# A change to a kernel

A Trainium2 kernel in raw Bass. Each change is traced through the code before it is run; then its result is given, and at the end why.

## The inputs

From the reference program:

~~~python
kernel_name = 'mk_macaron_d1_jaxref_r8_1f7e15'
_drawn_inputs = setup_inputs
def setup_inputs(seed: int=0):
    np.random.seed(seed)
    _w = jnp.asarray
    def _L0_attn_setup():
        import jax, jax.numpy as jnp
        import numpy as np
        from math import log2, floor
        HEADS = 16
        DIM_HEAD = 64
        SCALE = DIM_HEAD ** (-0.5)
        def _get_slopes(heads):
            def pow2_slopes(n):
                start = 2 ** (-2 ** (-(log2(n) - 3)))
                return [start * start ** i for i in range(n)]
            if log2(heads).is_integer():
                return pow2_slopes(heads)
            c = 2 ** floor(log2(heads))
            return pow2_slopes(c) + pow2_slopes(2 * c)[0::2][:heads - c]
        key = jax.random.key(seed)
        k1, k2, k3 = jax.random.split(key, 3)
        b, n, dim = (2, 256, 128)
        inner = HEADS * DIM_HEAD
        x = jax.random.normal(k1, (b, n, dim), dtype=jnp.float32)
        w_qkv = jax.random.normal(k2, (dim, 3 * inner), dtype=jnp.float32) * dim ** (-0.5)
        w_out = jax.random.normal(k3, (inner, dim), dtype=jnp.float32) * inner ** (-0.5)
        b_out = jnp.zeros((dim,), dtype=jnp.float32)
        return {'x': x, 'w_qkv': w_qkv, 'w_out': w_out, 'b_out': b_out}
    _L0_attn_in = _L0_attn_setup()
    def _L0_ffn_setup():
        import jax, jax.numpy as jnp
        import numpy as np
        import math
        BETA = 0.9
        THRESHOLD = 1.0
        NUM_STEPS = 5
        ALPHA = 2.0
        @jax.custom_vjp
        def spike_fn(u):
            return (u > 0).astype(u.dtype)
        def _spike_fwd(u):
            return (spike_fn(u), u)
        def _spike_bwd(u, g):
            s = jnp.pi / 2.0 * ALPHA * u
            return (g * (ALPHA / 2.0) / (1.0 + s * s),)
        spike_fn.defvjp(_spike_fwd, _spike_bwd)
        key = jax.random.key(seed)
        k1, k2, k3 = jax.random.split(key, 3)
        n_embd = 128
        x = jax.random.normal(k1, (4, 256, n_embd), dtype=jnp.float32)
        W_fc = jax.random.normal(k2, (4 * n_embd, n_embd), dtype=jnp.float32) / math.sqrt(n_embd)
        W_proj = jax.random.normal(k3, (n_embd, 4 * n_embd), dtype=jnp.float32) / math.sqrt(4 * n_embd)
        return {'x': x, 'W_fc': W_fc, 'W_proj': W_proj}
    _L0_ffn_in = _L0_ffn_setup()
    _d = {'L0_attn_x': _L0_attn_in['x'], 'L0_attn_w_qkv': _L0_attn_in['w_qkv'], 'L0_attn_w_out': _L0_attn_in['w_out'], 'L0_attn_b_out': _L0_attn_in['b_out'], 'L0_ffn_W_fc': _L0_ffn_in['W_fc'], 'L0_ffn_W_proj': _L0_ffn_in['W_proj']}
    _x0 = _d['L0_attn_x']
    _d['L0_attn_x'] = jax.random.normal(jax.random.fold_in(jax.random.key(seed), 1), (16, 512, 128), dtype=_x0.dtype)
    del _x0
    return _d
def setup_inputs(seed=0):
    import zlib
    import numpy as np
    out = dict(_drawn_inputs(seed))
    spreads = {'L0_attn_b_out': (0.0, 0.1)}
    factors = {}
    for name, (base, spread) in spreads.items():
        noise = np.random.default_rng([zlib.crc32(name.encode()), seed]).standard_normal(out[name].shape)
        drawn = base * np.exp(spread * noise) if base else spread * noise
        out[name] = jnp.asarray(drawn.astype(out[name].dtype))
    for name, factor in factors.items():
        out[name] = (out[name] * factor).astype(out[name].dtype)
    return out
~~~

## The kernel

This version passes the check below. Parts that the changes do not touch are left out, as marked.

~~~python
from contextlib import ExitStack
import concourse.bass as bass
from concourse import mybir
ALU = mybir.AluOpType
ACT = mybir.ActivationFunctionType
F32 = mybir.dt.float32
F32R = mybir.dt.float32r
P = 128
B, N, C = 16, 512, 128
HEADS, DH = 16, 64
F = 4 * C
NT = N // P
FC = F // P
PAIRS = HEADS // 2
# ... lines 15 to 17 left out
BETA, THRESHOLD, STEPS = 0.9, 1.0, 5
SLOPES = [2.0 ** (-0.5 * (h + 1)) for h in range(HEADS)]
MASKED = 3.0e38
# ... lines 21 to 32 stand in the diff
        for hh, jj in runs:
# ... lines 34 to 48 stand in the diff
        def sb(name, shape, dt=F32):
            return ctx.enter_context(nc.sbuf_tensor(name, shape, dt))
        def sem(name):
            return ctx.enter_context(nc.semaphore(name))
        banks = [ctx.enter_context(nc.psum_tensor(f"bank{i}", [P, 512], F32)) for i in range(8)]
        score_bank, turn_bank, pv_bank, side_bank = banks[0:3], banks[3:5], banks[5], banks[6:8]
# ... lines 55 to 61 stand in the diff
        wv_hi = sb("wv_hi", [P, INNER], F32R)
        wv_lo = sb("wv_lo", [P, INNER], F32R)
        wo = sb("wo", [P, PAIRS, C])
        wfc_hi = sb("wfc_hi", [P, F], F32R)
        wfc_lo = sb("wfc_lo", [P, F], F32R)
        wproj = sb("wproj", [P, FC, C])
        bias = sb("bias", [P, C])
        x_in = sb("x_in", [P, 2, NT, C])
        x1b = sb("x1b", [P, 2, NT, C])
# ... lines 71 to 77 stand in the diff
        rstd = sb("rstd", [P, 3, NT])
        xf_hi = sb("xf_hi", [P, N], F32R)
        xf_lo = sb("xf_lo", [P, N], F32R)
        xa_hi = sb("xa_hi", [P, 2, N], F32R)
        xa_lo = sb("xa_lo", [P, 2, N], F32R)
        relu = sb("relu", [P, 2, N])
        hid = sb("hid", [P, FC, N])
        ysb = sb("ysb", [P, N])
        negmem = sb("negmem", [P, N])
        drive = sb("drive", [P, N])
        spikes = sb("spikes", [P, N])
        g_hi = sb("g_hi", [P, 2, 2, N], F32R)
        g_lo = sb("g_lo", [P, 2, 2, N], F32R)
        vals = sb("vals", [P, 2, NT, 4 * DH])
        negsc = sb("negsc", [P, 3, N])
        negmax = sb("negmax", [P, 2, 8])
        sums = sb("sums", [P, 2, 8])
# ... lines 95 to 104 stand in the diff
        s_const, s_const0, s_dist0, s_wT, s_wTcopied = sem("s_const"), sem("s_const0"), sem("s_dist0"), sem("s_wT"), sem("s_wTcopied")
        s_a, s_acopied, s_split, s_alibi = sem("s_a"), sem("s_acopied"), sem("s_split"), sem("s_alibi")
        s_scores, s_biased, s_exp, s_rsum, s_norm = (sem(n) for n in ("s_scores", "s_biased", "s_exp", "s_rsum", "s_norm"))
        s_turned, s_turned_out, s_pv, s_att = (sem(n) for n in ("s_turned", "s_turned_out", "s_pv", "s_att"))
        s_g, s_ghi, s_glo, s_v, s_vals = (sem(n) for n in ("s_g", "s_ghi", "s_glo", "s_v", "s_vals"))
        s_fc, s_relu, s_hid, s_y, s_ysb, s_spk = (
            {w: sem(f"{n}{w}") for w in (1, 3)} for n in ("s_fc", "s_relu", "s_hid", "s_y", "s_ysb", "s_spk"))
        s_stats, s_mv, s_ve, s_rstd, s_xn, s_xT, s_xhi, s_xlo = (
            {w: sem(f"{n}{w}") for w in (1, 2, 3)}
            for n in ("s_stats", "s_mv", "s_ve", "s_rstd", "s_xn", "s_xT", "s_xhi", "s_xlo"))
        s_out, s_x1, s_x1b, s_x2, s_x3 = (sem(n) for n in ("s_out", "s_x1", "s_x1b", "s_x2", "s_x3"))
        def wait(eng, semaphore, value):
            if not isinstance(value, int) or value > 0:
                eng.wait_ge(semaphore, value)
        def tile_no(b, p, k):
            return b * (PAIRS * BEATS) + (p * BEATS + k + 1)
        def turn_no(b, p, t):
            return b * (PAIRS * len(TRUNS)) + (p * len(TRUNS) + t + 1)
        def pair_no(b, p):
            return b * PAIRS + (p + 1)
        def g_no(b, p, h):
            return b * HEADS + (2 * p + h + 1)
        def v_no(b, q, i):
            return b * PAIRS + (2 * q + i + 1)
        def before(b, p, back):
            return (b, p - back) if p >= back else (b - 1, p - back + PAIRS)
        def exists(b, p):
            return not isinstance(b, int) or (0 <= b < B)
        def freed(kind, i, b, s):
            if kind == "g":
                return s_glo, g_no(b, (s + 1) % PAIRS, i)
            if kind == "v":
                return s_vals, v_no(b, s // 2, i)
            if kind in ("t1", "t2", "t3"):
                return s_xlo[int(kind[1])], b + 1
# ... lines 140 to 156 stand in the diff
                slot(0, s, 0, (0, 1))
            with eng.Fori(1, B - 1, 2) as b:
                for ahead in range(2):
                    for s in range(PAIRS):
                        slot(b + ahead, s, (1 + ahead) % 2, (-1, 0, 1))
            for s in range(PAIRS):
                slot(B - 1, s, (B - 1) % 2, (-1, 0))
            tail()
        def side_at(s, k, offsets):
            return [(n, kind, i, off) for n, (ss, kk, kind, i, off) in enumerate(SIDE)
# ... lines 167 to 169 left out
        def _(sp):
            xt = x.rearrange("b (t p) c -> b p t c", p=P)
            ot = out.rearrange("b (t p) c -> b p t c", p=P)
            def load_x(b, par):
                wait(sp, s_x1, b - 1)
                sp.dma_start(x_in[:, par, :, :], xt[b] if isinstance(b, int) else
                             xt[bass.ds(b, 1)].rearrange("b p t c -> (b p) t c")).then_inc(s_xin[par], 16)
            def store_x(b):
                wait(sp, s_x3, b + 1)
                sp.dma_start(ot[b] if isinstance(b, int) else
                             ot[bass.ds(b, 1)].rearrange("b p t c -> (b p) t c"), x3[:, :, :]).then_inc(s_stored, 16)
            load_x(0, 0)
            sp.dma_start(fc_raw.rearrange("p (t c) -> p t c", c=C), w_fc.rearrange("(t p) c -> p t c", p=P)).then_inc(s_w, 16)
            sp.dma_start(proj_raw, w_proj).then_inc(s_w, 16)
            sp.dma_start(w_raw, w_qkv).then_inc(s_w, 16)
# ... lines 185 to 197 stand in the diff
            def product3(dst, w_hi, w_lo, m_hi, m_lo):
                pe.matmul(dst, w_hi, m_hi, start=True, stop=False)
                pe.matmul(dst, w_hi, m_lo, start=False, stop=False)
# ... lines 201 to 208 stand in the diff
                dst = score_bank[k % 3][:, 0:width * len(TILES[k])]
                rows = slice(i * P, (i + 1) * P)
                if len(TILES[k]) == 1:
                    hi, lo = g_hi[:, p % 2, heads.start, 0:width], g_lo[:, p % 2, heads.start, 0:width]
                else:
                    hi, lo = g_hi[:, p % 2, heads, 0:width], g_lo[:, p % 2, heads, 0:width]
# ... lines 215 to 221 stand in the diff
                wait(pe, s_turned_out, prev)
                col = 0
                for h, j in TRUNS[t]:
                    for i in range(j, NT):
                        mm = pe.transpose(turn_bank[n % 2][:, col:col + P],
# ... lines 227 to 237 stand in the diff
                    t, col = tiles[h]
# ... lines 239 to 246 stand in the diff
                    pe.wait_ge(s_xlo[2], b + 1)
                head = 2 * p + h
                product3(dst, a_hi[:, head, :], a_lo[:, head, :], xa_hi[:, par, :], xa_lo[:, par, :]).then_inc(s_g, 1)
            def v_tile(dst, q, i, par):
                for n in range(2):
                    rows = slice((2 * i + n) * P, (2 * i + n + 1) * P)
                    cols = slice(q * 4 * DH, (q + 1) * 4 * DH)
                    mm = product3(dst[:, n * 4 * DH:(n + 1) * 4 * DH], xa_hi[:, par, rows], xa_lo[:, par, rows],
                                  wv_hi[:, cols], wv_lo[:, cols])
                mm.then_inc(s_v, 1)
# ... lines 257 to 282 stand in the diff
                    wait(pe, *last)
                dst = side_bank[n % 2][:, :]
                b, par = b + off, (par + off) % 2
                if kind == "g":
                    g_tile(dst, b, (s + 1) % PAIRS, i, par)
                elif kind == "v":
                    v_tile(dst, s // 2, i, par)
                elif kind in ("t1", "t2", "t3"):
                    norm_turn(dst, int(kind[1]), b)
# ... lines 292 to 307 stand in the diff
                    for n, kind, i, off in side_at(s, k, offsets):
                        side(n, kind, i, off, b, s, par, last_user(n, b, offsets))
            def chain(b, names):
                tiles = [(n, s, kind, i) for n, (s, _, kind, i, off) in enumerate(SIDE) if kind in names]
                users = {}
                for n, s, kind, i in tiles:
                    side(n, kind, i, 0, b, s, b % 2, users.get(n % 2))
                    users[n % 2] = freed(kind, i, b, s)
                return users
            def head():
                pe.wait_ge(s_const, 2)
                pe.wait_ge(s_w, 16 * 5)
                for m in range(2 * PAIRS):
                    mm = pe.transpose(banks[m // 4][:, (m % 4) * P:(m % 4 + 1) * P], w_raw[:, m * P:(m + 1) * P], ident[:, :])
                    if m % 4 == 3:
                        mm.then_inc(s_wT, 1)
                for m in range(FC):
                    mm = pe.transpose(banks[4][:, m * P:(m + 1) * P], fc_raw[:, m * P:(m + 1) * P], ident[:, :])
                mm.then_inc(s_wT, 1)
                for m in range(FC):
                    mm = pe.transpose(banks[5][:, m * P:(m + 1) * P], proj_raw[:, m * P:(m + 1) * P], ident[:, :])
                mm.then_inc(s_wT, 1)
                pe.wait_ge(s_wTcopied, 4)
                for odd in range(2):
                    for m in range(PAIRS):
                        rows = slice(odd * DH, (odd + 1) * DH)
                        mm = pe.matmul(banks[(6, 0)[odd] + m // 4][:, (m % 4) * P:(m % 4 + 1) * P],
                                       w_qkT[rows, 1, m, :], w_qkT[rows, 0, m, :], start=True, stop=True)
                        if m % 4 == 3:
                            mm.then_inc(s_a, 1)
                pe.wait_ge(s_acopied, 4)
                pe.wait_ge(s_wTcopied, 6)
                users = chain(0, ("t1", "fc1", "y1", "t2"))
                for h in range(2):
                    n = len(SIDE) - 2 + h
                    side(n, "g", h, 0, 0, PAIRS - 1, 0, users.get(n % 2))
            def tail():
                for s in range(2):
# ... lines 346 to 353 stand in the diff
                dve.wait_ge(s_scores, tile_no(b, p, k))
            def bias_max(b, p, k):
                col = 0
                for h, i in TILES[k]:
                    ins = dve.tensor_tensor_reduce(negsc[:, k % 3, col:col + WIDTH[i]], score_bank[k % 3][:, col:col + WIDTH[i]],
                                                   alibi[:, 2 * p + h, N - WIDTH[i]:N], 1.0, MASKED, ALU.add, ALU.min,
                                                   negmax[:, p % 2, SEG[h, i]:SEG[h, i] + 1])
                    col += WIDTH[i]
                ins.then_inc(s_biased, 1)
            def recip(b, p, k):
# ... lines 364 to 374 stand in the diff
                ins.then_inc(s_stats[w], 1)
            def aggregate(w, b):
                for t in range(NT):
                    ins = dve.bn_aggr(meanvar[:, w - 1, t, :], stats[:, w - 1, t, :])
# ... lines 379 to 410 stand in the diff
                                         in1=src, op0=ALU.mult, op1=ALU.add).then_inc(done, 1)
            def finish1(b, par):
                add_spikes(x1[:, :, :], x_in[:, par, :, :], 1, b, s_x1)
            def stats2(b, par):
                dve.wait_ge(s_x1, b + 1)
                stats_of(2, x1, b)
# ... lines 417 to 429 stand in the diff
                add_spikes(x3[:, :, :], x2[:, :, :], 3, b, s_x3)
            def low_half(n, kind, i, b, s, par):
                src = side_bank[n % 2][:, :]
                if kind == "g":
                    p = (s + 1) % PAIRS
# ... lines 435 to 480 stand in the diff
                        if at == (s, k) and off in offsets:
                            dve.wait_ge(s_stats[w], b + off + 1)
                    if exists(b, s):
                        bias_wait(b, s, k)
                    last = (b, s, k - 2) if k >= 2 else (*before(b, s, 1), BEATS + k - 2)
                    if exists(*last[:2]):
                        recip(*last)
                    if exists(b, s):
                        bias_max(b, s, k)
# ... lines 490 to 502 stand in the diff
                    dve.wait_ge(s_wT, m + 1)
                    dve.tensor_copy(qkT[:, m * 512:(m + 1) * 512], banks[m][:, :]).then_inc(s_wTcopied, 1)
# ... lines 505 to 507 left out
                dve.tensor_tensor(wfc_lo[:, :], banks[4][:, :], wfc_hi[:, :].bitcast(F32), ALU.subtract).then_inc(s_wTcopied, 1)
                dve.wait_ge(s_wT, 6)
                dve.tensor_copy(wproj[:, :, :].rearrange("p t c -> p (t c)"), banks[5][:, :]).then_inc(s_wTcopied, 1)
                for odd in range(2):
                    for half in range(2):
                        n = 2 * odd + half
                        dve.wait_ge(s_a, n + 1)
                        src = banks[(6, 0)[odd] + half][:, :].rearrange("p (m c) -> p m c", c=C)
                        heads = slice(8 * half + odd, 8 * half + odd + 7, 2)
                        dve.tensor_scalar(a_hi[:, heads, :], src, -SCALE, None, ALU.mult).then_inc(s_split, 1)
                        dve.wait_ge(s_split, n + 2)
                        dve.scalar_tensor_tensor(out=a_lo[:, heads, :], in0=src, scalar=-SCALE,
                                                 in1=a_hi[:, heads, :].bitcast(F32), op0=ALU.mult,
                                                 op1=ALU.subtract).then_inc(s_acopied, 1)
                dve.tensor_copy(wv_hi[:, :], w_raw[:, 2 * INNER:3 * INNER]).then_inc(s_split, 1)
                dve.wait_ge(s_split, 6)
                dve.tensor_tensor(wv_lo[:, :], w_raw[:, 2 * INNER:3 * INNER], wv_hi[:, :].bitcast(F32),
                                  ALU.subtract).then_inc(s_split, 1)
                dve.wait_ge(s_split, 7)
                dve.wait_ge(s_xin[0], 16)
                stats_of(1, x_in[:, 0, :, :], 0)
                dve.wait_ge(s_stats[1], 1)
# ... lines 530 to 541 stand in the diff
                aggregate(2, 0)
                normalise(2, x1, 0)
                low_half(number("t2"), "t2", 0, 0, 0, 0)
                for h in range(2):
                    low_half(len(SIDE) - 2 + h, "g", h, 0, PAIRS - 1, 0)
                dve.wait_ge(s_alibi, 1)
            def tail():
# ... lines 549 to 562 stand in the diff
        def _(act):
            def exps(b, p, k):
                act.wait_ge(s_biased, tile_no(b, p, k))
                if k == 0:
                    bb, pp = before(b, p, 2)
                    wait(act, s_turned, turn_no(bb, pp, len(TRUNS) - 1))
                col = 0
                for h, i in TILES[k]:
                    seg = SEG[h, i]
                    ins = act.activation(prob[:, p % 2, h, PCOL[i]:PCOL[i] + WIDTH[i]], negsc[:, k % 3, col:col + WIDTH[i]],
                                         ACT.Exp, bias=negmax[:, p % 2, seg:seg + 1], scale=-1.0,
                                         accum_out=sums[:, p % 2, seg:seg + 1])
                    col += WIDTH[i]
                ins.then_inc(s_exp, 1)
            def turned_out(b, p, t):
                act.wait_ge(s_turned, turn_no(b, p, t))
                if t == 0:
# ... lines 580 to 591 stand in the diff
                    hi = xa_hi[:, par, :] if w == 2 else xf_hi[:, :]
                    if w == 1:
                        wait(act, s_fc[3], (b - 2) * FC)
                    if w == 3:
                        wait(act, s_fc[1], (b + 2) * FC + FC if not isinstance(b, int) else (min(b + 2, B - 1) + 1) * FC)
                    act.copy(hi, src).then_inc(s_xhi[w], 1)
                elif kind in ("fc1", "fc3"):
                    w = int(kind[2])
                    act.wait_ge(s_fc[w], b * FC + (i + 1))
                    if i >= 2:
                        act.wait_ge(s_hid[w], b * FC + (i - 1))
# ... lines 603 to 614 stand in the diff
                        high_half(n, kind, i, b + off, s, (par + off) % 2)
                    if exists(b, s):
                        exps(b, s, k)
# ... lines 618 to 623 stand in the diff
                        high_half(n, kind, i, b, s, b % 2)
            def head():
                chain(0, ("t1", "fc1", "y1", "t2"))
                for h in range(2):
                    high_half(len(SIDE) - 2 + h, "g", h, 0, PAIRS - 1, 0)
            def tail():
                for s in range(2):
                    slot(B, s, B % 2, ())
                chain(B - 1, ("t3", "fc3", "y3"))
            run(act, slot, head, tail)
        @block.gpsimd
        def _(pool):
            def norm(b, p, k):
                pool.wait_ge(s_rsum, tile_no(b, p, k))
                for h, i in TILES[k]:
                    seg = SEG[h, i]
                    pr = prob[:, p % 2, h, PCOL[i]:PCOL[i] + WIDTH[i]]
                    ins = pool.tensor_tensor(pr, pr, rsum[:, p % 2, seg:seg + 1].to_broadcast([P, WIDTH[i]]), ALU.mult)
                ins.then_inc(s_norm, 1)
            def square(w, i, b, offsets=(1,)):
# ... lines 644 to 652 stand in the diff
                pool.tensor_tensor(vareps[:, w - 1, :], meanvar[:, w - 1, :, 1], eps[:, :], ALU.add).then_inc(s_ve[w], 1)
                pool.wait_ge(s_ve[w], b + 1)
                pool.tensor_tensor(rstd[:, w - 1, :], vareps[:, w - 1, :], minus_half[:, :], ALU.pow).then_inc(s_rstd[w], 1)
            def slot(b, s, par, offsets):
                for k in range(BEATS):
                    last = (b, s, k - 2) if k >= 2 else (*before(b, s, 1), BEATS + k - 2)
                    if exists(*last[:2]):
                        norm(*last)
# ... lines 661 to 672 stand in the diff
                pool.wait_ge(s_const0, 1)
# ... lines 674 to 680 stand in the diff
                for i in range(FC):
                    square(1, i, 0)
                inverse_std(2, 0)
            def tail():
                for s in range(2):
                    slot(B, s, B % 2, ())
                inverse_std(3, B - 1)
                for i in range(FC):
                    square(3, i, B - 1)
# ... lines 690 to 710 left out
~~~

## The check

Each version is built for the chip and then run in the instruction-level simulator with its race detector on. The run must end, and the outputs must be finite and agree with the reference within bounds. A version can fail by a data race, a semaphore race, a deadlock, NaN or inf, wrong values, a read of memory that it has not written, or a refusal by the build. The simulator fills memory that was never written with NaN and refuses most reads of bytes that still belong to an earlier tile.

## Change 1, to the kernel above

~~~diff
--- before.py
+++ after.py
@@ -21,12 +21,17 @@
 TILES = [[(0, 3)], [(1, 3)], [(0, 2)], [(1, 2)], [(0, 1), (1, 1)], [(0, 0), (1, 0)]]
 BEATS = len(TILES)
 SEG = {hi: n for n, hi in enumerate(x for t in TILES for x in t)}
+SEG_TILE = {hi: k for k, t in enumerate(TILES) for hi in t}
 WIDTH = [(i + 1) * P for i in range(NT)]
 PCOL = [sum(WIDTH[i + 1:]) for i in range(NT)]
 PHEAD = sum(WIDTH)
-TRUNS = [[(0, 0)], [(1, 0)], [(0, 1), (0, 3)], [(1, 1), (1, 3)], [(0, 2), (1, 2)]]
-TBEAT = [2, 2, 3, 4, 5]
-PVORDER = [0, 1, 3, 2]
+TRUNS = [[(0, 2), (1, 2)], [(0, 1), (0, 3)], [(1, 1), (1, 3)], [(0, 0)], [(1, 0)]]
+TNEEDS = [max(SEG_TILE[h, i] for h, j in runs for i in range(j, NT)) for runs in TRUNS]
+TBEAT = [1, 2, 3, 4, 5]
+ATTBEAT = 5
+PVBEAT = [1, 2, 3, 4]
+GBEAT_LAST = [4, 5]
+GBEAT = [3, 4]
 def place_of(h, j):
     for t, runs in enumerate(TRUNS):
         col = 0
@@ -34,15 +39,23 @@
             if (hh, jj) == (h, j):
                 return t, col
             col += (NT - jj) * P
+def beats_from(slot, beat, counts):
+    at = [divmod(slot * BEATS + beat + n, BEATS) for n in range(len(counts))]
+    return [x for x, c in zip(at, counts) for _ in range(c)]
 SIDE = sorted(
-    [(s, 3 + h, "g", h, 0 if s < PAIRS - 1 else 1) for s in range(PAIRS) for h in range(2)]
+    [(s, (GBEAT if s < PAIRS - 1 else GBEAT_LAST)[h], "g", h, 0 if s < PAIRS - 1 else 1) for s in range(PAIRS) for h in range(2)]
     + [(s, i, "v", i, 0) for s in range(1, PAIRS, 2) for i in range(2)]
-    + [(1, 2, "t1", 0, 1), (2, 2, "fc1", 0, 1), (2, 3, "fc1", 1, 1), (3, 2, "fc1", 2, 1), (3, 3, "fc1", 3, 1),
-       (4, 1, "y1", 0, 1), (7, 2, "t2", 0, 1)]
-    + [(2, 0, "out", 0, -1), (4, 0, "t3", 0, -1), (4, 3, "fc3", 0, -1), (5, 2, "fc3", 1, -1),
-       (5, 3, "fc3", 2, -1), (6, 0, "fc3", 3, -1), (6, 2, "y3", 0, -1)],
+    + [(0, 4, "t1", 0, 1), (1, 2, "fc1", 0, 1), (1, 3, "fc1", 1, 1), (1, 4, "fc1", 2, 1), (2, 0, "fc1", 3, 1),
+       (2, 3, "y1", 0, 1), (2, 4, "y1", 1, 1), (6, 1, "t2", 0, 1)]
+    + [(2, 1, "out", 0, -1), (2, 2, "out", 1, -1), (3, 2, "out", 2, -1), (3, 3, "out", 3, -1),
+       (4, 3, "t3", 0, -1), (5, 2, "fc3", 0, -1), (5, 3, "fc3", 1, -1), (5, 4, "fc3", 2, -1), (6, 0, "fc3", 3, -1),
+       (6, 2, "y3", 0, -1), (6, 3, "y3", 1, -1)],
     key=lambda x: (x[0], x[1], x[2] == "g"))
-assert len(SIDE) % 2 == 0
+SPIKE1 = beats_from(3, 0, [1] * 14)
+SPIKE3 = beats_from(6, 4, [1, 1, 2, 2, 2, 2, 2, 2])
+LN1 = dict(stats=(0, 0), aggregate=(0, 1), rstd=(0, 1), normalise=(0, 3))
+LN2 = dict(stats=(5, 2), aggregate=(5, 3), rstd=(5, 4), normalise=(6, 0))
+LN3 = dict(stats=(3, 5), aggregate=(4, 0), rstd=(4, 1), normalise=(4, 2))
 def macaron_kernel(nc: bass.Bass, x, w_qkv, w_out, b_out, w_fc, w_proj, out):
     ctx = ExitStack()
     with ctx:
@@ -55,7 +68,6 @@
         ident = sb("ident", [P, P])
         minus_half = sb("minus_half", [P, NT])
         eps = sb("eps", [P, NT])
-        dist = sb("dist", [P, N])
         alibi = sb("alibi", [P, HEADS, N])
         a_hi = sb("a_hi", [P, HEADS, C], F32R)
         a_lo = sb("a_lo", [P, HEADS, C], F32R)
@@ -71,7 +83,7 @@
         x1 = sb("x1", [P, NT, C])
         x2 = sb("x2", [P, NT, C])
         x3 = sb("x3", [P, NT, C])
-        xn = sb("xn", [P, 3, NT, C])
+        xn = sb("xn", [P, 2, NT, C])
         stats = sb("stats", [P, 3, NT, 6])
         meanvar = sb("meanvar", [P, 3, NT, 2])
         vareps = sb("vareps", [P, 3, NT])
@@ -95,10 +107,11 @@
         rsum = sb("rsum", [P, 2, 8])
         prob = sb("prob", [P, 2, 2, PHEAD])
         probT = sb("probT", [P, 2, len(TRUNS), N])
-        attT = sb("attT", [P, PAIRS, N])
+        attT = sb("attT", [P, PAIRS + 2, N])
         w_raw = prob[:, :, :, :].rearrange("p a h n -> p (a h n)")[:, 0:3 * INNER]
         w_qkT = prob[:, :, :, :].rearrange("p a h n -> p (a h n)")[:, 3 * INNER:5 * INNER].rearrange(
             "p (t m c) -> p t m c", t=2, c=C)
+        dist = probT[:, 1, 0, :]
         fc_raw, proj_raw = probT[:, 0, 0, :], probT[:, 0, 1, :]
         s_w, s_stored = sem("s_w"), sem("s_stored")
         s_xin = [sem("s_xin_even"), sem("s_xin_odd")]
@@ -140,17 +153,19 @@
             if kind in ("fc1", "fc3"):
                 return s_relu[int(kind[2])], b * FC + (i + 1)
             if kind in ("y1", "y3"):
-                return s_ysb[int(kind[1])], b + 1
-            return s_x2, b + 1
+                return s_ysb[int(kind[1])], b * 2 + (i + 1)
+            return s_x2, b * NT + (i + 1)
         def last_user(n, b, offsets):
-            m = n - 2
-            while m >= 0 and SIDE[m][4] not in offsets:
-                m -= 2
-            if m >= 0:
+            for m in range(n - 1, -1, -1):
                 s, _, kind, i, off = SIDE[m]
-                return freed(kind, i, b + off, s)
-            s, _, kind, i, off = SIDE[m + len(SIDE)]
+                if m % 2 == n % 2 and off in offsets:
+                    return freed(kind, i, b + off, s)
+            m = len(SIDE) - 1 - (len(SIDE) - 1 - n) % 2
+            s, _, kind, i, off = SIDE[m]
+            assert kind == "g"
             return freed(kind, i, b - 1 + off, s)
+        def att_at(p, par):
+            return PAIRS + p if p < 2 and par else p
         def run(eng, slot, head, tail):
             head()
             for s in range(PAIRS):
@@ -185,13 +200,14 @@
             sp.dma_start(bias[:, :], b_out.rearrange("(a c) -> a c", a=1).to_broadcast([P, C])).then_inc(s_w, 16)
             sp.dma_start(wo[:, :, :], w_out.rearrange("(m p) c -> p m c", p=P)).then_inc(s_w, 16)
             load_x(1, 1)
-            with sp.Fori(0, B // 2 - 1) as i:
-                b = i * 2 + 1
+            load_x(2, 0)
+            with sp.Fori(0, B // 2 - 2) as i:
                 for ahead in range(2):
-                    load_x(b + ahead + 1, ahead % 2)
-                    store_x(b + ahead - 1)
-            store_x(B - 2)
-            store_x(B - 1)
+                    load_x(i * 2 + 3 + ahead, 1 - ahead)
+                    store_x(i * 2 + ahead)
+            load_x(B - 1, 1)
+            for b in range(B - 4, B):
+                store_x(b)
             sp.wait_ge(s_stored, 16 * B)
         @block.tensor
         def _(pe):
@@ -201,8 +217,8 @@
                 return pe.matmul(dst, w_lo, m_hi, start=False, stop=True)
             def scores(b, p, k, par):
                 i = TILES[k][0][1]
-                if k == 0 or k == 1:
-                    pe.wait_ge(s_glo, g_no(b, p, k))
+                if i == NT - 1:
+                    pe.wait_ge(s_glo, g_no(b, p, TILES[k][0][0]))
                 wait(pe, s_biased, tile_no(b, p, k - 3))
                 heads = slice(TILES[k][0][0], TILES[k][-1][0] + 1)
                 width = WIDTH[i]
@@ -215,7 +231,7 @@
                     dst = dst.rearrange("p (h n) -> p h n", h=2)
                 product3(dst, xa_hi[:, par, rows], xa_lo[:, par, rows], hi, lo).then_inc(s_scores, 1)
             def turn(b, p, t):
-                pe.wait_ge(s_norm, tile_no(b, p, BEATS - 1))
+                pe.wait_ge(s_norm, tile_no(b, p, TNEEDS[t]))
                 n = len(TRUNS) * p + t
                 bb, pp = before(b, p, 1)
                 prev = turn_no(b, p, t - 2)
@@ -227,11 +243,10 @@
                                           prob[:, p % 2, h, PCOL[i] + j * P:PCOL[i] + (j + 1) * P], ident[:, :])
                         col += P
                 mm.then_inc(s_turned, 1)
-            def pv(b, p, k):
-                j = PVORDER[k]
+            def pv(b, p, j):
                 tiles = [place_of(h, j) for h in range(2)]
                 pe.wait_ge(s_turned_out, turn_no(b, p, max(t for t, _ in tiles)))
-                if k == 0:
+                if j == 0:
                     pe.wait_ge(s_vals, v_no(b, p // 2, 1))
                     wait(pe, s_att, pair_no(b, p - 1))
                 for h in range(2):
@@ -239,8 +254,8 @@
                     width = (NT - j) * P
                     mm = pe.matmul(pv_bank[h * DH:(h + 1) * DH, j * P:N],
                                    vals[:, (p // 2) % 2, j, (p % 2) * P + h * DH:(p % 2) * P + (h + 1) * DH],
-                                   probT[:, p % 2, t, col:col + width], start=(k == 0), stop=(k == 3))
-                if k == 3:
+                                   probT[:, p % 2, t, col:col + width], start=(j == 0), stop=(j == NT - 1))
+                if j == NT - 1:
                     mm.then_inc(s_pv, 1)
             def g_tile(dst, b, p, h, par):
                 if (p, h) == (0, 0):
@@ -257,26 +272,26 @@
             def norm_turn(dst, w, b):
                 pe.wait_ge(s_xn[w], b + 1)
                 for t in range(NT):
-                    mm = pe.transpose(dst[:, t * P:(t + 1) * P], xn[:, w - 1, t, :], ident[:, :])
+                    mm = pe.transpose(dst[:, t * P:(t + 1) * P], xn[:, w % 2, t, :], ident[:, :])
                 mm.then_inc(s_xT[w], 1)
             def fc_tile(dst, w, i, b):
                 if i == 0:
                     pe.wait_ge(s_xlo[w], b + 1)
                 rows = slice(i * P, (i + 1) * P)
                 product3(dst, wfc_hi[:, rows], wfc_lo[:, rows], xf_hi[:, :], xf_lo[:, :]).then_inc(s_fc[w], 1)
-            def y_tile(dst, w, b):
+            def y_tile(dst, w, half, b):
                 for i in range(FC):
                     pe.wait_ge(s_hid[w], b * FC + (i + 1))
-                    for t in range(NT):
-                        mm = pe.matmul(dst[:, t * C:(t + 1) * C], hid[:, i, t * P:(t + 1) * P], wproj[:, i, :],
+                    for t in range(2):
+                        rows = slice((2 * half + t) * P, (2 * half + t + 1) * P)
+                        mm = pe.matmul(dst[:, t * C:(t + 1) * C], hid[:, i, rows], wproj[:, i, :],
                                        start=(i == 0 and t == 0), stop=(i == FC - 1), skip_group_check=True)
                 mm.then_inc(s_y[w], 1)
-            def out_tile(dst, b):
+            def out_tile(dst, t, b, par):
                 pe.wait_ge(s_att, pair_no(b, PAIRS - 1))
-                for t in range(NT):
-                    for m in range(PAIRS):
-                        mm = pe.matmul(dst[:, t * C:(t + 1) * C], attT[:, m, t * P:(t + 1) * P], wo[:, m, :],
-                                       start=(m == 0), stop=(m == PAIRS - 1))
+                for m in range(PAIRS):
+                    mm = pe.matmul(dst[:, 0:C], attT[:, att_at(m, par), t * P:(t + 1) * P], wo[:, m, :],
+                                   start=(m == 0), stop=(m == PAIRS - 1))
                 mm.then_inc(s_out, 1)
             def side(n, kind, i, off, b, s, par, last):
                 if last:
@@ -292,16 +307,17 @@
                 elif kind in ("fc1", "fc3"):
                     fc_tile(dst, int(kind[2]), i, b)
                 elif kind in ("y1", "y3"):
-                    y_tile(dst, int(kind[1]), b)
+                    y_tile(dst, int(kind[1]), i, b)
                 else:
-                    out_tile(dst, b)
+                    out_tile(dst, i, b, par)
             def slot(b, s, par, offsets):
                 t_of, pv_of = before(b, s, 1), before(b, s, 2)
                 for k in range(BEATS):
                     if exists(b, s):
                         scores(b, s, k, par)
-                    if k < 4 and exists(*pv_of):
-                        pv(*pv_of, k)
+                    for j in range(NT):
+                        if PVBEAT[j] == k and exists(*pv_of):
+                            pv(*pv_of, j)
                     for t in range(len(TRUNS)):
                         if TBEAT[t] == k and exists(*t_of):
                             turn(*t_of, t)
@@ -346,8 +362,6 @@
                     slot(B, s, B % 2, ())
                 chain(B - 1, ("out", "t3", "fc3", "y3"))
             run(pe, slot, head, tail)
-        def beat_of(kind, i):
-            return [(s, k) for s, k, kk, ii, _ in SIDE if (kk, ii) == (kind, i)]
         @block.vector
         def _(dve):
             def bias_wait(b, p, k):
@@ -364,11 +378,6 @@
                 dve.wait_ge(s_exp, tile_no(b, p, k))
                 cols = slice(SEG[TILES[k][0]], SEG[TILES[k][-1]] + 1)
                 dve.reciprocal(rsum[:, p % 2, cols], sums[:, p % 2, cols]).then_inc(s_rsum, 1)
-            def att_out(b, p):
-                dve.wait_ge(s_pv, pair_no(b, p))
-                if p == 0:
-                    wait(dve, s_out, b)
-                dve.tensor_copy(attT[:, p, :], pv_bank[:, :]).then_inc(s_att, 1)
             def stats_of(w, src, b):
                 for t in range(NT):
                     ins = dve.bn_stats(stats[:, w - 1, t, :], src[:, t, :])
@@ -379,32 +388,36 @@
                 ins.then_inc(s_mv[w], 1)
             def normalise(w, src, b):
                 dve.wait_ge(s_rstd[w], b + 1)
-                wait(dve, s_xT[w], b)
+                if w == 2:
+                    wait(dve, s_xT[2], b)
+                elif w == 1:
+                    wait(dve, s_xT[3], b - 2)
+                else:
+                    wait(dve, s_xT[1], min(b + 3, B) if isinstance(b, int) else b + 3)
                 for t in range(NT):
-                    ins = dve.tensor_scalar(xn[:, w - 1, t, :], src[:, t, :], meanvar[:, w - 1, t, 0:1],
+                    ins = dve.tensor_scalar(xn[:, w % 2, t, :], src[:, t, :], meanvar[:, w - 1, t, 0:1],
                                             rstd[:, w - 1, t:t + 1], ALU.subtract, ALU.mult)
                 ins.then_inc(s_xn[w], 1)
             spike_ops = 3 * (STEPS - 1) + 1
-            def spike_round(w, b, r):
-                base = b * spike_ops + 3 * r
-                if r == 0:
-                    dve.wait_ge(s_ysb[w], b + 1)
-                    dve.tensor_scalar(spikes[:, :], ysb[:, :], THRESHOLD, None, ALU.is_gt).then_inc(s_spk[w], 1)
-                    dve.scalar_tensor_tensor(out=drive[:, :], in0=ysb[:, :], scalar=BETA, in1=ysb[:, :],
-                                             op0=ALU.mult, op1=ALU.add).then_inc(s_spk[w], 1)
-                    dve.wait_ge(s_spk[w], base + 2)
-                    dve.scalar_tensor_tensor(out=negmem[:, :], in0=ysb[:, :], scalar=THRESHOLD, in1=drive[:, :],
-                                             op0=ALU.is_gt, op1=ALU.subtract).then_inc(s_spk[w], 1)
-                    return
-                dve.wait_ge(s_spk[w], base)
-                dve.scalar_tensor_tensor(out=spikes[:, :], in0=negmem[:, :], scalar=-THRESHOLD, in1=spikes[:, :],
-                                         op0=ALU.is_lt, op1=ALU.add).then_inc(s_spk[w], 1)
-                if r < STEPS - 1:
-                    dve.scalar_tensor_tensor(out=drive[:, :], in0=negmem[:, :], scalar=-BETA, in1=ysb[:, :],
-                                             op0=ALU.mult, op1=ALU.add).then_inc(s_spk[w], 1)
-                    dve.wait_ge(s_spk[w], base + 2)
-                    dve.scalar_tensor_tensor(out=negmem[:, :], in0=negmem[:, :], scalar=-THRESHOLD, in1=drive[:, :],
-                                             op0=ALU.is_lt, op1=ALU.subtract).then_inc(s_spk[w], 1)
+            def spike_step(w, b, n):
+                base = b * spike_ops
+                if n < 2:
+                    dve.wait_ge(s_ysb[w], b * 2 + 2)
+                else:
+                    dve.wait_ge(s_spk[w], base + (n if n % 3 != 1 else n - 1))
+                mem, sign, fires = (ysb, 1.0, ALU.is_gt) if n < 3 else (negmem, -1.0, ALU.is_lt)
+                if n == 0:
+                    ins = dve.tensor_scalar(spikes[:, :], mem[:, :], THRESHOLD, None, fires)
+                elif n % 3 == 0:
+                    ins = dve.scalar_tensor_tensor(out=spikes[:, :], in0=mem[:, :], scalar=sign * THRESHOLD, in1=spikes[:, :],
+                                                   op0=fires, op1=ALU.add)
+                elif n % 3 == 1:
+                    ins = dve.scalar_tensor_tensor(out=drive[:, :], in0=mem[:, :], scalar=sign * BETA, in1=ysb[:, :],
+                                                   op0=ALU.mult, op1=ALU.add)
+                else:
+                    ins = dve.scalar_tensor_tensor(out=negmem[:, :], in0=mem[:, :], scalar=sign * THRESHOLD, in1=drive[:, :],
+                                                   op0=fires, op1=ALU.subtract)
+                ins.then_inc(s_spk[w], 1)
             def add_spikes(dst, src, w, b, done):
                 dve.wait_ge(s_spk[w], b * spike_ops + spike_ops)
                 dve.scalar_tensor_tensor(out=dst, in0=spikes[:, :].rearrange("p (t c) -> p t c", c=C), scalar=0.5 / STEPS,
@@ -417,13 +430,13 @@
                 for t in range(NT):
                     ins = dve.tensor_tensor(x1b[:, par, t, :], x1[:, t, :], bias[:, :], ALU.add)
                 ins.then_inc(s_x1b, 1)
-            def residual2(n, b, par):
-                dve.wait_ge(s_out, b + 1)
-                dve.wait_ge(s_x1b, b + 1)
-                dve.tensor_tensor(x2[:, :, :], side_bank[n % 2][:, :].rearrange("p (t c) -> p t c", c=C),
-                                  x1b[:, par, :, :], ALU.add).then_inc(s_x2, 1)
+            def residual2(n, t, b, par):
+                dve.wait_ge(s_out, b * NT + (t + 1))
+                if t == 0:
+                    dve.wait_ge(s_x1b, b + 1)
+                dve.tensor_tensor(x2[:, t, :], side_bank[n % 2][:, 0:C], x1b[:, par, t, :], ALU.add).then_inc(s_x2, 1)
             def stats3(b):
-                dve.wait_ge(s_x2, b + 1)
+                dve.wait_ge(s_x2, b * NT + NT)
                 stats_of(3, x2, b)
             def finish3(b):
                 wait(dve, s_stored, b * 16)
@@ -435,46 +448,41 @@
                     dve.wait_ge(s_ghi, g_no(b, p, i))
                     dve.tensor_tensor(g_lo[:, p % 2, i, :], src, g_hi[:, p % 2, i, :].bitcast(F32),
                                       ALU.subtract).then_inc(s_glo, 1)
-                elif kind == "v":
-                    q = s // 2
-                    dve.wait_ge(s_v, v_no(b, q, i))
-                    wait(dve, s_pv, pair_no(b, 2 * q - 3))
-                    dve.tensor_copy(vals[:, q % 2, 2 * i:2 * i + 2, :], src.rearrange("p (t n) -> p t n", t=2)).then_inc(s_vals, 1)
                 elif kind in ("t1", "t2", "t3"):
                     w = int(kind[1])
                     dve.wait_ge(s_xhi[w], b + 1)
                     hi, lo = (xa_hi[:, par, :], xa_lo[:, par, :]) if w == 2 else (xf_hi[:, :], xf_lo[:, :])
                     dve.tensor_tensor(lo, src, hi.bitcast(F32), ALU.subtract).then_inc(s_xlo[w], 1)
                 elif kind == "out":
-                    residual2(n, b, par)
+                    residual2(n, i, b, par)
             def steps(b, s, k, par, offsets):
                 if 1 in offsets:
                     nb, npar = b + 1, 1 - par
-                    if (s, k) == (0, 3):
+                    if (s, k) == LN1["stats"]:
                         dve.wait_ge(s_xin[npar], (nb - npar) * 8 + 16)
                         stats_of(1, x_in[:, npar, :, :], nb)
-                    if (s, k) == (1, 1):
+                    if (s, k) == LN1["normalise"]:
                         normalise(1, x_in[:, npar, :, :], nb)
-                    if (s, k) in SPIKE1:
-                        spike_round(1, nb, SPIKE1.index((s, k)))
-                    if (s, k) == (6, 0):
+                    for n in range(spike_ops):
+                        if (s, k) == SPIKE1[n]:
+                            spike_step(1, nb, n)
+                    if (s, k) == SPIKE1[spike_ops]:
                         finish1(nb, npar)
-                    if (s, k) == (6, 1):
+                    if (s, k) == LN2["stats"]:
                         stats2(nb, npar)
-                    if (s, k) == (7, 1):
+                    if (s, k) == LN2["normalise"]:
                         normalise(2, x1, nb)
                 if -1 in offsets:
-                    if (s, k) == (2, 2):
+                    if (s, k) == LN3["stats"]:
                         stats3(b - 1)
-                    if (s, k) == (3, 0):
+                    if (s, k) == LN3["normalise"]:
                         normalise(3, x2, b - 1)
-                    if (s, k) in SPIKE3:
-                        spike_round(3, b - 1, SPIKE3.index((s, k)))
-                    if (s, k) == (7, 5):
+                    for n in range(spike_ops):
+                        if (s, k) == SPIKE3[n]:
+                            spike_step(3, b - 1, n)
+                    if (s, k) == SPIKE3[spike_ops]:
                         finish3(b - 1)
-            AGGREGATE = [((0, 5), 1, 1), ((2, 4), 3, -1), ((6, 3), 2, 1)]
-            SPIKE1 = [(4, 4), (5, 0), (5, 2), (5, 4), (5, 5)]
-            SPIKE3 = [(6, 5), (7, 0), (7, 2), (7, 3), (7, 4)]
+            AGGREGATE = [(LN1["aggregate"], 1, 1), (LN3["aggregate"], 3, -1), (LN2["aggregate"], 2, 1)]
             def slot(b, s, par, offsets):
                 for k in range(BEATS):
                     for at, w, off in AGGREGATE:
@@ -490,13 +498,11 @@
                     for at, w, off in AGGREGATE:
                         if at == (s, k) and off in offsets:
                             aggregate(w, b + off)
-                    if k == 4 and exists(*before(b, s, 2)):
-                        att_out(*before(b, s, 2))
                     for n, kind, i, off in side_at(s, k - 1, offsets):
                         low_half(n, kind, i, b + off, s, (par + off) % 2)
                     steps(b, s, k, par, offsets)
-            def number(kind):
-                return [n for n, x in enumerate(SIDE) if x[2] == kind][0]
+            def number(kind, i=0):
+                return [n for n, x in enumerate(SIDE) if x[2:4] == (kind, i)][0]
             def head():
                 qkT = w_qkT.rearrange("p t m c -> p (t m c)")
                 for m in range(4):
@@ -530,12 +536,12 @@
                 aggregate(1, 0)
                 dve.wait_ge(s_const, 3)
                 for h in range(HEADS):
-                    ins = dve.tensor_scalar(alibi[:, h, :], dist[:, :], SLOPES[h], None, ALU.mult)
+                    ins = dve.tensor_scalar(alibi[:, h, :], dist, SLOPES[h], None, ALU.mult)
                 ins.then_inc(s_alibi, 1)
                 normalise(1, x_in[:, 0, :, :], 0)
                 low_half(number("t1"), "t1", 0, 0, 0, 0)
-                for r in range(STEPS):
-                    spike_round(1, 0, r)
+                for n in range(spike_ops):
+                    spike_step(1, 0, n)
                 finish1(0, 0)
                 stats2(0, 0)
                 dve.wait_ge(s_stats[2], 1)
@@ -549,14 +555,15 @@
                 for s in range(2):
                     slot(B, s, B % 2, ())
                 b = B - 1
-                low_half(number("out"), "out", 0, b, 0, b % 2)
+                for t in range(NT):
+                    low_half(number("out", t), "out", t, b, 0, b % 2)
                 stats3(b)
                 dve.wait_ge(s_stats[3], b + 1)
                 aggregate(3, b)
                 normalise(3, x2, b)
                 low_half(number("t3"), "t3", 0, b, 0, b % 2)
-                for r in range(STEPS):
-                    spike_round(3, b, r)
+                for n in range(spike_ops):
+                    spike_step(3, b, n)
                 finish3(b)
             run(dve, slot, head, tail)
         @block.scalar
@@ -580,12 +587,22 @@
                     bb, pp = before(b, p, 2)
                     wait(act, s_pv, pair_no(bb, pp))
                 act.copy(probT[:, p % 2, t, :], turn_bank[(len(TRUNS) * p + t) % 2][:, :]).then_inc(s_turned_out, 1)
+            def att_out(b, p, par):
+                act.wait_ge(s_pv, pair_no(b, p))
+                if p == 2:
+                    wait(act, s_out, b * NT)
+                act.copy(attT[:, att_at(p, par), :], pv_bank[:, :]).then_inc(s_att, 1)
             def high_half(n, kind, i, b, s, par):
                 src = side_bank[n % 2][:, :]
                 if kind == "g":
                     p = (s + 1) % PAIRS
                     act.wait_ge(s_g, g_no(b, p, i))
                     act.copy(g_hi[:, p % 2, i, :], src).then_inc(s_ghi, 1)
+                elif kind == "v":
+                    q = s // 2
+                    act.wait_ge(s_v, v_no(b, q, i))
+                    wait(act, s_pv, pair_no(b, 2 * q - 3))
+                    act.copy(vals[:, q % 2, 2 * i:2 * i + 2, :], src.rearrange("p (t n) -> p t n", t=2)).then_inc(s_vals, 1)
                 elif kind in ("t1", "t2", "t3"):
                     w = int(kind[1])
                     act.wait_ge(s_xT[w], b + 1)
@@ -603,12 +620,12 @@
                     act.activation(relu[:, i % 2, :], src, ACT.Relu).then_inc(s_relu[w], 1)
                 elif kind in ("y1", "y3"):
                     w = int(kind[1])
-                    act.wait_ge(s_y[w], b + 1)
+                    act.wait_ge(s_y[w], b * 2 + (i + 1))
                     if w == 1:
                         wait(act, s_x3, b - 2)
                     else:
                         wait(act, s_x1, b + 3 if not isinstance(b, int) else min(b + 3, B))
-                    act.copy(ysb[:, :], src).then_inc(s_ysb[w], 1)
+                    act.copy(ysb[:, i * 2 * C:(i + 1) * 2 * C], src[:, 0:2 * C]).then_inc(s_ysb[w], 1)
             def slot(b, s, par, offsets):
                 for k in range(BEATS):
                     for n, kind, i, off in side_at(s, k - 1, offsets):
@@ -618,6 +635,8 @@
                     for t in range(len(TRUNS)):
                         if TBEAT[t] == k and exists(*before(b, s, 1)):
                             turned_out(*before(b, s, 1), t)
+                    if k == ATTBEAT and exists(*before(b, s, 2)):
+                        att_out(*before(b, s, 2), par if s >= 2 else 1 - par)
             def chain(b, names):
                 for n, (s, _, kind, i, off) in enumerate(SIDE):
                     if kind in names:
@@ -644,9 +663,9 @@
                 pool.wait_ge(s_relu[w], b * FC + (i + 1))
                 if i == 0:
                     if w == 1:
-                        wait(pool, s_y[3], b - 2)
+                        wait(pool, s_y[3], (b - 2) * 2)
                     else:
-                        wait(pool, s_y[1], b + 3 if not isinstance(b, int) else min(b + 3, B))
+                        wait(pool, s_y[1], (b + 3 if not isinstance(b, int) else min(b + 3, B)) * 2)
                 pool.tensor_tensor(hid[:, i, :], relu[:, i % 2, :], relu[:, i % 2, :], ALU.mult).then_inc(s_hid[w], 1)
             def inverse_std(w, b):
                 pool.wait_ge(s_mv[w], b + 1)
@@ -661,12 +680,12 @@
                     for n, kind, i, off in side_at(s, k - 1, offsets):
                         if kind in ("fc1", "fc3"):
                             square(int(kind[2]), i, b + off)
-                    for at, w, off in (((0, 5), 1, 1), ((2, 5), 3, -1), ((6, 4), 2, 1)):
+                    for at, w, off in ((LN1["rstd"], 1, 1), (LN3["rstd"], 3, -1), (LN2["rstd"], 2, 1)):
                         if at == (s, k) and off in offsets:
                             inverse_std(w, b + off)
             def head():
                 pool.memset(ident[:, :], 0.0).then_inc(s_const0, 1)
-                pool.iota(dist[:, :], pattern=[[-1, N]], base=N - P, channel_multiplier=1,
+                pool.iota(dist, pattern=[[-1, N]], base=N - P, channel_multiplier=1,
                           allow_small_or_imprecise_dtypes=True).then_inc(s_dist0, 1)
                 pool.memset(eps[:, :], EPS)
                 pool.memset(minus_half[:, :], -0.5).then_inc(s_const, 1)
@@ -674,7 +693,7 @@
                 pool.affine_select(out=ident[:, :], in_=ident[:, :], compare_op=ALU.not_equal, fill=1.0, base=0,
                                    pattern=[[-1, P]], channel_multiplier=1).then_inc(s_const, 1)
                 pool.wait_ge(s_dist0, 1)
-                pool.affine_select(out=dist[:, :], in_=dist[:, :], compare_op=ALU.is_ge, fill=MASKED, base=N - P,
+                pool.affine_select(out=dist, in_=dist, compare_op=ALU.is_ge, fill=MASKED, base=N - P,
                                    pattern=[[-1, N]], channel_multiplier=1).then_inc(s_const, 1)
                 pool.wait_ge(s_const, 1)
                 inverse_std(1, 0)
~~~

### Trace

Step 1. The diff in order.
- Constants: adds `SEG_TILE`, `TNEEDS`, `ATTBEAT`, `PVBEAT`, `GBEAT`, `GBEAT_LAST`; reorders `TRUNS`, `TBEAT`.
- `SIDE`: g of s=7 goes to beats 4 and 5; y splits into 2 and out into 4; the even-length assert goes. `SPIKE1/3` and `LN1..3` become tables.
- SBUF: `dist` aliases `probT[:, 1, 0, :]`; `xn` 3→2 slots; `attT` 8→10 slots.
- `freed`, `last_user`, `att_at`: thresholds on s_ysb, s_x2, s_glo.
- Sync queue: `load_x(2, 0)` is hoisted and the Fori shortened.
- PE: `scores`, `turn`, `pv`, `norm_turn`, `y_tile`, `out_tile`.
- DVE: `att_out` and v evacuation leave; `normalise` gets new waits; `spike_step` is per instruction; `residual2` is per tile.
- ACT: gains `att_out` and v; ysb is copied in halves.
- Pool: s_y thresholds doubled, rstd beats from the tables, `dist` operand.

Step 2. Space: attT +4096 bytes per partition, xn −2048, dist −2048. Net zero.

Step 3. Turns. Run 0 needs tiles 0,2 and 1,3, so TNEEDS=3; runs 1 and 2 need 4; runs 3 and 4 need 5. Pool norms the previous pair's tile 4 at beat 0 and tile 5 at beat 1, ahead of TBEAT 2 and 4. Run widths: 256+256, 384+128, 512. `pv` j=0 needs runs 3 and 4 of a pair turned one slot earlier, held by `pe.wait_ge(s_turned_out, ...)`. j=0 also covers the full bank width with `start=(j == 0)`, so later j accumulate. This holds.

Step 4. Does the alias of `dist` get overwritten early? `probT[:, 1, 0, :]` is first written by `turned_out` for p=1, t=0. That needs s_turned, s_norm, s_rsum, s_exp and s_biased, and DVE reaches `bias_max` only after `dve.wait_ge(s_alibi, 1)`. fc_raw and proj_raw sit in probT slot 0. No overlap.

Step 5. xn slots: w=1 and w=3 share slot 1. In iteration b, `normalise(1)` for b+1 runs at (0,3) with s_xT[3] >= b-1, covering t3 up to batch b-2, whose write was in iteration b-1. `normalise(3)` for b-1 runs at (4,2) with s_xT[1] >= b+2, covering t1 of b+1 at (0,4). In the tail the value is min(18,16)=16, and t1 totals 16. In iteration 1, norm1(2) has no direct wait on t1(1), but DVE already passed `dve.wait_ge(s_xhi[w], b + 1)` for t1(1), and ACT raised that after s_xT[1]. Ordered.

Step 6. Loads: head issues 0, 1, 2. The Fori has 6 trips, i=0 loading 3 and 4 and storing 0 and 1; i=5 loads 13 and 14 and stores 10 and 11. Then load 15 and stores 12..15. load_x(2) waits s_x1 >= 1, raised in the DVE head. Store 0 needs finish3(0) of iteration 1, and load 4, queued behind it, is first needed in iteration 3. All 16 stores are issued.

Step 7. attT. `att_at` gives p<2 of odd batches slots 8 and 9. For p=2 ACT waits s_out >= b*NT, and the out tiles of b-1 are issued at (2,1)..(3,3), while att_out for p=2 comes in slot 4. In slots 0 and 1 the pair is 6 or 7, which parity does not affect. The pv bank is protected by `wait(pe, s_att, pair_no(b, p - 1))`. Good.

Step 8. SIDE length: 16 g + 8 v + 8 + 11 = 43, odd. Do banks clash? Bank is n%2 by index; the final two entries are g at n=41 (7,4) and n=42 (7,5). For n=0, `m = len(SIDE) - 1 - (len(SIDE) - 1 - n) % 2` gives 42, for n=1 gives 41; both are g with off 1, so the assert holds and the wait is on g of batch b, pair 0. Parity matches the bank, so the odd length is harmless in itself.

Step 9. Who evacuates each side tile? PE issues at `side_at(s, k, offsets)` for k in 0..5. ACT and DVE evacuate with `side_at(s, k - 1, offsets)` inside `for k in range(BEATS)`, that is beats −1..4. Before the change the latest SIDE beat was 4 (g at 3+h), so every entry was reached. Now n=42 is at (7,5). Reaching it needs k=6, while BEATS=6 stops at k=5.

Is there another path? The ACT slot has, per beat, high_half, exps, turned_out, att_out, and then `def chain` follows; the DVE slot ends each beat with `steps(...)` and is followed by `number`. Neither has a post-loop pass. `head` handles the last two entries by index for batch 0 only (`high_half(len(SIDE) - 2 + h, "g", h, 0, PAIRS - 1, 0)`), and `tail` has no g.

The filter line of `side_at` is left out. Could it wrap beat −1 to the previous slot's beat 5? The callers would then pass the new slot: at (b+1, 0), `p = (s + 1) % PAIRS` is 1, not 0, and `b + off` with off=1 is b+2. Such a call would wait for s_g >= g_no(2, 1, 1)=36 at the start of iteration 1, which PE has not produced (18 by then). A filter that folds beat 5 into beat 4 would make PE's own call at beat 4 issue it as well. No filter that leaves PE issuing once makes these callers serve the tile.

Step 10. Count s_glo. Head: 2 (pair 0 of batch 0). Iteration 0, slots 0..6: two each at beats 3 and 4, evacuated at 4 and 5, total 16. Slot 7: h=0 at beat 4 is evacuated at k=5, total 17. h=1 at beat 5: PE runs the matmuls and raises s_g to 18, but no `s_ghi` and no `s_glo` follow. Total stays 17.

Step 11. Consumer: iteration 1, slot 0, beat 1, `scores(1, 0, 1)`: TILES[1] is (1,3), i=3=NT-1, so `pe.wait_ge(s_glo, g_no(b, p, TILES[k][0][0]))` asks g_no(1,0,1) = 16+0+1+1 = 18. The semaphore is at 17. DVE's next g is n=0, issued by PE at (0,3), behind this wait. DVE itself stops at beat 1 on `dve.wait_ge(s_scores, tile_no(1, 0, 1))`, ACT at exps for the same tile on s_biased, and Pool on s_rsum. Nothing can raise s_glo, so PE, DVE, ACT and Pool all stand still.

Step 12. Remaining places. `spike_step`: 13 steps raise s_spk; n%3==1 waits base+n−1, the rest base+n; n<2 waits both ysb halves. SPIKE1 has 14 entries from (3,0) to (5,1), before LN2 stats at (5,2); SPIKE3 ends at (7,5). `y_tile`: only the first matmul of the half has start, so its clear covers the bank and the t=1 group overwrites, as the Trainium skill's PSUM page describes for cleared bits. Pool's doubled s_y values match two increments per batch. v on ACT: s_pv pair 2q−3 is the last reader of vals q%2. Nothing in iteration 0 appears unordered.

Step 13. Weighing. The new waits on xn, attT, probT and x_in close. The unserved side tile at (7,5) is certain on every schedule, and it is met at the first beats of batch 1. The forecast is a hang, with s_glo at 17 against a wait for 18.

Verdict before the run: it deadlocks (chance of passing: 5 in 100).

### Result

The version deadlocked.

~~~text
DeadlockException: Deadlock detected!
simulate(): machine quiescent with 9 timeline(s) still parked — deadlock:
  Core 0: DVE waits for PE, PE waits for DVE.
  The program has branches, so an instruction said to be still to come may never run.
  Core 0: DVE is stuck at I-4479 (RegisterAlu, just before kernel.py:380): s_scores (Sem113) is 49 and must be >= 50. PE I-911 (Matmult, kernel.py:217) adds 1 on each pass of its loop, and PE is stuck in that loop at I-916; 143 more instructions would add to it.
  Core 0: PE is stuck at I-916 (RegisterAlu, just before kernel.py:215): s_glo (Sem124) is 17 and must be >= 18. DVE I-4517 (TensorTensor, kernel.py:449) would add 1, but comes 31 instructions after I-4479, where DVE is stuck; 43 more instructions would add to it.
  Core 0: SP is stuck at I-8605 (FusedRegOps, just before kernel.py:194): s_x3 (Sem167) is 0 and must be >= 1. DVE I-5016 (TensorScalarPtr, kernel.py:423) would add 1, but comes 395 instructions after I-4479, where DVE is stuck; 3 more instructions would add to it.
  Core 0: PL is stuck at I-7915 (TensorTensor, kernel.py:660): s_rsum (Sem116) is 47 and must be >= 48. DVE I-4459 (Reciprocal, kernel.py:380) adds 1 on each pass of its loop, and DVE is stuck in that loop at I-4479; 145 more instructions would add to it.
~~~

## Trying a fix

Steps 9 to 11 found it: `GBEAT_LAST = [4, 5]` puts the last g tile at beat 5, beyond `side_at(s, k - 1, offsets)`. Hence PE at I-916 sees s_glo 17 against 18, and DVE at I-4479 sees s_scores 49 against 50. An evacuable beat is needed.

~~~diff
--- before.py
+++ after.py
@@ -31,5 +31,5 @@
 ATTBEAT = 5
 PVBEAT = [1, 2, 3, 4]
-GBEAT_LAST = [4, 5]
+GBEAT_LAST = [3, 4]
 GBEAT = [3, 4]
 def place_of(h, j):
~~~

Slot 7 now issues its g tiles at beats 3 and 4; ACT and DVE serve them at 4 and 5, so s_glo reaches 18 before batch 1. `SIDE` keeps 43 entries with g at 41 and 42, so banks and head indices stand. t2 at (6, 1) is early enough. The risk is a fault in the off -1 work and the tail, never reached by the failed run; recounted, their thresholds agree. Chance of passing: 87 in 100.

The patched version passed the check.

The pass confirms that s_glo reaches its counts and that the off -1 work and the tail hold in the simulator; the patched version was not run on a chip. The patch cures the fault, for ACT and DVE now really serve the tile. It gives up the later beats of slot 7's g tiles, which leaves `GBEAT_LAST` equal to `GBEAT`; the rest of the change stays.

## Why change 1 failed

The rule is that a side tile needs a trip of the consumers' loop one beat after PE issues it; it comes from the code, where the `k - 1` calls end with `range(BEATS)`. Before the change the latest side beat was 4, from `3 + h`, which protected these lines. A chip would hang as well: the Trainium skill's page on debugging hangs names unsatisfiable semaphore waits as a cause.

The trace in hindsight. Step 9 decided it and steps 10 and 11 gave the counts; these hold. The printed message does not show ACT's stop from step 11. Step 9 also argued about the left-out filter line of `side_at`; its 36 against 18 is right, but its close, that no filter which leaves PE issuing once makes these callers serve the tile, is false. A filter comparing `min(kk, 4)` with `k` would have PE issue the tile once, at beat 4, and the consumers take it at k=5. The printed code did not rule that out; the failed run does, since nothing served the tile. The patched version differs only in the beats of these g tiles, so its pass supports, in the simulator, the closings on xn, attT, probT, loads, turns and spikes in steps 3 to 7 and 12, and the odd `SIDE` length of step 8.

To carry over. When a schedule table is moved to later beats, check that the last entry still falls inside every consumer's loop where the consumer runs a beat behind the producer, and count the semaphore over the slot boundary.
